# A change to a kernel

A Trainium2 kernel in Tile for eight cores. Each change is traced through the code before it is run; then its result is given, and at the end why.

## The inputs

From the reference program:

~~~python
kernel_name = 'mk_seq_postln_d1_jaxref_r8_254fb9'
_drawn_inputs = setup_float32
def setup_float32(seed: int=0):
    np.random.seed(seed)
    _w = jnp.asarray
    def _L0_attn_setup():
        import jax, jax.numpy as jnp
        import numpy as np
        NUM_HEADS = 16
        HIDDEN = 128
        HEAD = HIDDEN // NUM_HEADS
        key = jax.random.key(0)
        k1, k2 = jax.random.split(key)
        embeddings = jax.random.normal(k1, (4, 256, HIDDEN), dtype=jnp.float32)
        w_qkv = jax.random.normal(k2, (HIDDEN, 3 * HIDDEN), dtype=jnp.float32) * (1.0 / np.sqrt(HIDDEN))
        return {'embeddings': embeddings, 'w_qkv': w_qkv}
    _L0_attn_in = _L0_attn_setup()
    def _L0_ffn_setup():
        import jax, jax.numpy as jnp
        import numpy as np
        B, S, D = (2, 64, 128)
        E, K, I = (16, 8, 128)
        I_SH = 128
        ROUTE_SCALE = 2.826
        key = jax.random.key(0)
        ks = jax.random.split(key, 8)
        s = 0.02
        return {'x': jax.random.normal(ks[0], (B, S, D), dtype=jnp.float32), 'gate_w': jax.random.normal(ks[1], (E, D), dtype=jnp.float32) * s, 'expert_bias': jnp.zeros((E,), dtype=jnp.float32), 'w_gate': jax.random.normal(ks[2], (E, I, D), dtype=jnp.float32) * s, 'w_up': jax.random.normal(ks[3], (E, I, D), dtype=jnp.float32) * s, 'w_down': jax.random.normal(ks[4], (E, D, I), dtype=jnp.float32) * s, 'shared_gate_w': jax.random.normal(ks[5], (I_SH, D), dtype=jnp.float32) * s, 'shared_up_w': jax.random.normal(ks[6], (I_SH, D), dtype=jnp.float32) * s, 'shared_down_w': jax.random.normal(ks[7], (D, I_SH), dtype=jnp.float32) * s}
    _L0_ffn_in = _L0_ffn_setup()
    _d = {'L0_attn_embeddings': _L0_attn_in['embeddings'], 'L0_attn_w_qkv': _L0_attn_in['w_qkv'], 'L0_ffn_gate_w': _L0_ffn_in['gate_w'], 'L0_ffn_expert_bias': _L0_ffn_in['expert_bias'], 'L0_ffn_w_gate': _L0_ffn_in['w_gate'], 'L0_ffn_w_up': _L0_ffn_in['w_up'], 'L0_ffn_w_down': _L0_ffn_in['w_down'], 'L0_ffn_shared_gate_w': _L0_ffn_in['shared_gate_w'], 'L0_ffn_shared_up_w': _L0_ffn_in['shared_up_w'], 'L0_ffn_shared_down_w': _L0_ffn_in['shared_down_w']}
    _x0 = _d['L0_attn_embeddings']
    _d['L0_attn_embeddings'] = jax.random.normal(jax.random.fold_in(jax.random.key(0), 1), (8, 512, 128), dtype=_x0.dtype)
    del _x0
    return _d
def setup_float32(seed=0):
    import zlib
    import numpy as np
    out = dict(_drawn_inputs(seed))
    spreads = {'L0_ffn_expert_bias': (0.0, 0.8)}
    factors = {'L0_ffn_gate_w': 8.0,
     'L0_ffn_w_gate': 8.0,
     'L0_ffn_w_up': 8.0,
     'L0_ffn_w_down': 8.0,
     'L0_ffn_shared_gate_w': 8.0,
     'L0_ffn_shared_up_w': 8.0,
     'L0_ffn_shared_down_w': 8.0}
    for name, (base, spread) in spreads.items():
        noise = np.random.default_rng([zlib.crc32(name.encode()), seed]).standard_normal(out[name].shape)
        drawn = base * np.exp(spread * noise) if base else spread * noise
        out[name] = jnp.asarray(drawn.astype(out[name].dtype))
    for name, factor in factors.items():
        out[name] = (out[name] * factor).astype(out[name].dtype)
    return out
def setup_inputs():
    return {k: jnp.asarray(v).astype(jnp.bfloat16) for k, v in setup_float32(0).items()}
~~~

## The kernel

This version passes the check below.

~~~python
from contextlib import ExitStack
import numpy as np
import concourse.bass as bass
import concourse.tile as tile
from concourse import mybir
BF = mybir.dt.bfloat16
F32 = mybir.dt.float32
ALU = mybir.AluOpType
ACTF = mybir.ActivationFunctionType
D = 128
NB = 4
H = 16
HD = 8
E = 16
NT = 32
SCALE = 1.0 / float(np.sqrt(128.0))
ROUTE_SCALE = 2.826
EPS = 1e-5
LIM = 10.0
SENDS = ((0, 1), (2,), (3,))
UP_PLAN = (
    ((13, 0, 4), (15, 4, 2), (16, 6, 2), (17, 8, 2), (18, 10, 2), (19, 12, 2), (20, 14, 2)),
    ((21, 0, 4), (23, 4, 2), (24, 6, 2), (25, 8, 4), (26, 12, 4)),
    ((28, 0, 4), (29, 4, 4), (30, 8, 4), (31, 12, 4)),
)
EVAC_PLAN = ((13, 17, 18, 20), (21, 25, 26, 27), (28, 29, 30, 31))
def input_shard_spec():
    return {"L0_attn_embeddings": (("core_a", "core_b", "hbm"), None, None)}
def kernel(tc, ins, outs):
    nc = tc.nc
    x_in = ins["L0_attn_embeddings"]
    out = outs[0]
    with (
        tc.sbuf_pool(name="const", bufs=1) as cp,
        tc.sbuf_pool(name="work", bufs=2) as wp,
        tc.sbuf_pool(name="pexp", bufs=4) as pp,
        tc.psum_pool(name="psS", bufs=2) as psS,
        tc.psum_pool(name="psC", bufs=1) as psC,
        tc.psum_pool(name="psM", bufs=3) as psM,
        tc.tile_pool(name="dram", bufs=1, space=bass.MemoryType.DRAM) as dp,
        ExitStack() as order,
    ):
        order.enter_context(tc.manual_schedule())
        xT = cp.tile([128, 512], BF, name="xT")
        nc.sync.dma_start_transpose(out=xT[:], in_=x_in[0, :, :])
        wqkv = cp.tile([128, 3 * D], BF, name="wqkv")
        nc.scalar.dma_start(out=wqkv[:], in_=ins["L0_attn_w_qkv"][:, :])
        mask_np = np.zeros((128, 2 * H), np.float32)
        for p in range(128):
            mask_np[p, p // HD] = LIM
            mask_np[p, H + p // HD] = -LIM
        mask_t = nc.inline_tensor(mask_np, name="hmask")
        mask = cp.tile([128, 2 * H], F32, name="mask")
        nc.scalar.dma_start(out=mask[:], in_=mask_t[:, :])
        nc.scalar.preload_act_table_set("exp_and_others")
        x_tok = cp.tile([128, NB, D], BF, name="x_tok")
        gw = cp.tile([16, D], BF, name="gw")
        ebias16 = cp.tile([128, E], BF, name="ebias16")
        wT = {nm: cp.tile([128, E + 1, 128], BF, name="wT" + nm) for nm in "ugd"}
        for nm, key, skey in (
            ("u", "L0_ffn_w_up", "L0_ffn_shared_up_w"),
            ("g", "L0_ffn_w_gate", "L0_ffn_shared_gate_w"),
            ("d", "L0_ffn_w_down", "L0_ffn_shared_down_w"),
        ):
            nc.sync.dma_start_transpose(
                out=wT[nm][:, 0:E, :].rearrange("p e i -> p (e i)"),
                in_=ins[key][:, :, :].rearrange("e i d -> (e i) d"),
            )
            nc.sync.dma_start_transpose(out=wT[nm][:, E, :], in_=ins[skey][:, :])
            if nm == "u":
                nc.sync.dma_start(out=x_tok[:, 0:2, :], in_=x_in[0, 0:256, :].rearrange("(p b) d -> p b d", b=2))
                nc.sync.dma_start(out=x_tok[:, 2:4, :], in_=x_in[0, 256:512, :].rearrange("(b p) d -> p b d", p=128))
                nc.sync.dma_start(out=gw[:], in_=ins["L0_ffn_gate_w"][:, :])
                nc.sync.dma_start(out=ebias16[:], in_=ins["L0_ffn_expert_bias"][:].partition_broadcast(128))
        zt = cp.tile([128, 128], BF, name="zt")
        nc.vector.memset(zt[:], 0.0)
        idf = cp.tile([128, 128], F32, name="idf")
        idb = cp.tile([128, 128], BF, name="idb")
        mhalf = cp.tile([128, 1], F32, name="mhalf")
        nc.gpsimd.memset(idf[:], 1.0)
        nc.gpsimd.affine_select(
            out=idf[:], in_=idf[:], pattern=[[-1, 128]], compare_op=ALU.is_equal,
            fill=0.0, base=0, channel_multiplier=1,
        )
        nc.vector.tensor_copy(out=idb[:], in_=idf[:])
        nc.vector.memset(mhalf[:], -0.5)
        vaug = cp.tile([128, NB, H, HD + 1], BF, name="vaug")
        nc.vector.memset(vaug[:], 1.0)
        warm = psM.tile([128, 128], F32, tag="m", name="warm")
        def warmup(n):
            for i in range(n):
                nc.tensor.matmul(warm[:], lhsT=zt[:], rhs=zt[:], start=True, stop=True)
        warmup(24)
        xT01 = xT[:, 0:256].rearrange("p (t b) -> p b t", b=2)
        q_ps = psM.tile([128, 128], F32, tag="m", name="q_ps")
        nc.tensor.matmul(q_ps[:], lhsT=wqkv[:, 0:D], rhs=xT01[:, 0, :], start=True, stop=True)
        k_ps = psS.tile([128, 512], F32, tag="S", name="k_ps")
        nc.tensor.matmul(k_ps[:], lhsT=wqkv[:, D:2 * D], rhs=xT[:], start=True, stop=True)
        k2_ps = psS.tile([128, 512], F32, tag="S", name="k2_ps")
        nc.tensor.matmul(k2_ps[:], lhsT=wqkv[:, D:2 * D], rhs=xT[:], start=True, stop=True)
        q2_ps = psM.tile([128, 384], F32, tag="m", name="q2_ps")
        nc.tensor.matmul(q2_ps[:, 0:128], lhsT=wqkv[:, 0:D], rhs=xT01[:, 1, :], start=True, stop=True)
        nc.tensor.matmul(q2_ps[:, 128:384], lhsT=wqkv[:, 0:D], rhs=xT[:, 256:512], start=True, stop=True)
        warmup(5)
        v_ps = psM.tile([128, NB, D], F32, tag="m", name="v_ps")
        def emit_v():
            for b in range(NB):
                nc.tensor.matmul(
                    v_ps[:, b, :], lhsT=xT[:, b * 128:(b + 1) * 128], rhs=wqkv[:, 2 * D:3 * D], start=True, stop=True
                )
        kT = cp.tile([128, 512], BF, name="kT")
        qT = cp.tile([128, 512], BF, name="qT")
        kTm = [cp.tile([128, 512], BF, name=f"kTm{h}") for h in range(H)]
        def clip(dst, src):
            nc.vector.tensor_scalar(dst, src, LIM, -LIM, ALU.min, ALU.max)
        def kmask(h, src=None, eng=None):
            (eng or nc.vector).tensor_scalar(
                kTm[h][:], (kT if src is None else src)[:], mask[:, h:h + 1], mask[:, H + h:H + h + 1], ALU.min, ALU.max
            )
        clip(qT[:, 0:128], q_ps[:])
        kmask(0, k_ps)
        nc.scalar.activation(kT[:], k2_ps[:], ACTF.Copy)
        kmask(1)
        gwT = cp.tile([128, 16], F32, name="gwT")
        ebias = cp.tile([128, E], F32, name="ebias")
        x1 = [cp.tile([128, D], F32, name=f"x1_{b}") for b in range(NB)]
        x1T = cp.tile([128, 512], BF, name="x1T")
        uc = [cp.tile([128, E, 128], BF, name=f"uc{b}") for b in range(3)]
        us = {b: cp.tile([128, E, 128], BF, name=f"us{b}") for b in range(3)}
        cb = [cp.tile([128, E, 128], BF, name=f"cb{b}") for b in range(2)]
        widths = [len(g) * D + (2 if 0 in g else 0) for g in SENDS]
        mine = [cp.tile([128, w], BF, name=f"mine{k}") for k, w in enumerate(widths)]
        every = [cp.tile([128, 8, w], BF, name=f"every{k}") for k, w in enumerate(widths)]
        amax = cp.tile([128, 2], F32, name="amax")
        ones = cp.tile([128, 1], BF, name="ones")
        nc.gpsimd.memset(ones[:], 1.0)
        cdram = dp.tile([2, E, 128], BF, name="cdram")
        S_tiles, P_tiles, ctxs = {}, {}, {}
        def emit_S(n, gap=0):
            b, t = divmod(n, 8)
            S = psS.tile([128, 2, NB, 128], F32, tag="S", name="S")
            S_tiles[n] = S
            for ii in range(2):
                for kb in range(NB):
                    nc.tensor.matmul(
                        S[:, ii, kb, :], lhsT=kTm[2 * t + ii][:, kb * 128:(kb + 1) * 128],
                        rhs=qT[:, b * 128:(b + 1) * 128], start=True, stop=True,
                    )
                if ii == 0 and gap < 0:
                    emit_v()
        def emit_exp(n):
            P = pp.tile([128, 2, NB, 128], BF, tag="P", name="P")
            P_tiles[n] = P
            if n == 0:
                for ii in range(2):
                    nc.scalar.activation(P[:, ii, :, :], S_tiles[n][:, ii, :, :], ACTF.Exp, scale=SCALE)
            else:
                nc.scalar.activation(P[:], S_tiles[n][:], ACTF.Exp, scale=SCALE)
        def emit_ctx(n):
            b, t = divmod(n, 8)
            if t == 0:
                ctxs[b] = psC.tile([128, H, HD + 1], F32, tag="c", name="ctx")
            P = P_tiles.pop(n)
            for ii in range(2):
                for kb in range(NB):
                    nc.tensor.matmul(
                        ctxs[b][:, 2 * t + ii, :], lhsT=P[:, ii, kb, :], rhs=vaug[:, kb, 2 * t + ii, :],
                        start=(t == 0 and ii == 0 and kb == 0),
                        stop=(t == 7 and ii == 1 and kb == NB - 1),
                        skip_group_check=True,
                    )
        st_ = {}
        def rstd_of(mv):
            ve = wp.tile([128, 1], F32, tag="ve", name="ve")
            nc.gpsimd.tensor_scalar(ve[:], mv[:, 1:2], EPS, None, ALU.add)
            r = wp.tile([128, 1], F32, tag="r", name="rstd")
            nc.gpsimd.tensor_tensor(r[:], ve[:], mhalf[:], ALU.pow)
            return r
        between = {}
        def ln1_ops(b):
            ctx = ctxs[b]
            rec = wp.tile([128, H], F32, tag="rec", name="rec")
            at = wp.tile([128, H, HD], F32, tag="at", name="at")
            y = wp.tile([128, D], F32, tag="y", name="y")
            st = wp.tile([128, 6], F32, tag="st", name="st")
            mv = wp.tile([128, 2], F32, tag="mv", name="mv")
            yield nc.vector.reciprocal(rec[:], ctx[:, :, HD])
            yield nc.vector.tensor_tensor(
                at[:], ctx[:, :, 0:HD], rec[:].unsqueeze(2).broadcast_to([128, H, HD]), ALU.mult
            )
            for f in between.pop(b, ()):
                f()
            yield nc.vector.tensor_tensor(y[:], at[:].rearrange("p h d -> p (h d)"), x_tok[:, b, :], ALU.add)
            yield nc.vector.bn_stats(st[:], y[:])
            yield nc.vector.bn_aggr(mv[:], st[:])
            st_[b] = dict(y=y, mv=mv, r=rstd_of(mv))
        def ln1_a(b):
            for _ in ln1_ops(b):
                pass
        def alternate(*chains):
            live = list(chains)
            while live:
                for c in list(live):
                    if next(c, live) is live:
                        live.remove(c)
        def ln1_b(b):
            s = st_[b]
            nc.vector.tensor_scalar(x1[b][:], s["y"][:], s["mv"][:, 0:1], s["r"][:], ALU.subtract, ALU.mult)
        def ln1_c(b, warm=0):
            xp = psM.tile([128, 128], F32, tag="m", name="xp")
            for i in range(warm):
                nc.tensor.matmul(xp[:], lhsT=zt[:], rhs=zt[:], start=True, stop=True)
            nc.tensor.transpose(xp[:], x1[b][:], idf[:])
            x1Tf = wp.tile([128, 128], F32, tag="x1Tf", name="x1Tf")
            nc.vector.tensor_copy(out=x1T[:, b * 128:(b + 1) * 128], in_=xp[:])
            nc.vector.tensor_copy(out=x1Tf[:], in_=xp[:])
            st_[b]["x1Tf"] = x1Tf
        def gate_a(b):
            gp = psM.tile([128, E], F32, tag="m", name="gp")
            nc.tensor.matmul(gp[:], lhsT=st_[b]["x1Tf"][:], rhs=gwT[:], start=True, stop=True)
            st_[b]["gp"] = gp
        def gate_b(b, silu, part=None):
            if part != 1:
                gp = st_[b]["gp"]
                ex = wp.tile([128, E], F32, tag="ex", name="ex")
                e1 = wp.tile([128, E], F32, tag="e1", name="e1")
                if not silu:
                    gm = wp.tile([128, E], F32, tag="gm", name="gm")
                    nc.vector.tensor_scalar(gm[:], gp[:], -80.0, None, ALU.max)
                    st_[b]["gm"] = gm
                else:
                    nc.vector.tensor_scalar_add(e1[:], gp[:], 1e-12)
                    nc.scalar.activation(ex[:], e1[:], ACTF.Silu)
                st_[b]["ex"], st_[b]["e1"] = ex, e1
                if part == 0:
                    return
            for _ in gate_ops(b, silu):
                pass
        def gate_exp(b):
            nc.scalar.activation(st_[b]["ex"][:], st_[b]["gm"][:], ACTF.Exp, scale=-1.0)
        def gate_ops(b, silu, g=None):
            g = g or st_[b]
            ex, e1 = g["ex"], g["e1"]
            s = wp.tile([128, E], F32, tag="s", name="s")
            sel = wp.tile([128, E], F32, tag="sel", name="sel")
            m8 = wp.tile([128, 8], F32, tag="m8", name="m8")
            rep = wp.tile([128, E], F32, tag="rep", name="rep")
            w = wp.tile([128, E], F32, tag="w", name="w")
            sw = wp.tile([128, 1], F32, tag="sw", name="sw")
            rs = wp.tile([128, 1], F32, tag="rs", name="rs")
            c = wp.tile([128, E], BF, tag="c", name="c")
            if not silu:
                yield nc.vector.tensor_scalar_add(e1[:], ex[:], 1.0)
                yield nc.vector.reciprocal(s[:], e1[:])
            else:
                rg = wp.tile([128, E], F32, tag="rg", name="rg")
                yield nc.vector.reciprocal(rg[:], e1[:])
                yield nc.vector.tensor_tensor(s[:], ex[:], rg[:], ALU.mult)
            yield nc.vector.tensor_tensor(sel[:], s[:], ebias[:], ALU.add)
            yield nc.vector.max(m8[:], sel[:])
            yield nc.vector.match_replace(rep[:], m8[:], sel[:], -3.0e38)
            yield nc.vector.scalar_tensor_tensor(w[:], rep[:], -2.9e38, s[:], ALU.is_lt, ALU.mult, accum_out=sw[:])
            yield nc.vector.reciprocal(rs[:], sw[:])
            yield nc.vector.tensor_scalar(c[:], w[:], rs[:], ROUTE_SCALE, ALU.mult, ALU.mult)
            g["c"] = c
        def gate_dma(b):
            ct = psM.tile([16, 128], BF, tag="m", name="ct")
            nc.tensor.transpose(ct[:], st_[b]["c"][:], idb[:])
            cT = wp.tile([16, 128], BF, tag="cT", name="cT")
            nc.vector.tensor_copy(out=cT[:], in_=ct[:])
            nc.sync.dma_start(out=cdram[b, :, :], in_=cT[:])
            nc.sync.dma_start(
                out=cb[b][:], in_=cdram[b, :, :].rearrange("e t -> (e t)").partition_broadcast(128)
            )
        def gate_pe(b, half):
            cbp = psM.tile([128, 8, 128], BF, tag="m", name="cbp")
            c = st_[b]["c"]
            for i in range(8):
                e = 8 * half + i
                nc.tensor.transpose(cbp[:, i, :], c[:, e:e + 1].broadcast_to([128, 128]), idb[:])
            return cbp
        def up_mm(b, e0, n, pool, tag):
            ps = pool.tile([128, n, 128], F32, tag=tag, name="u_ps")
            for i in range(n):
                nc.tensor.matmul(
                    ps[:, i, :], lhsT=wT["u"][:, e0 + i, :], rhs=x1T[:, b * 128:(b + 1) * 128], start=True, stop=True
                )
            return ps
        up_cur = {}
        def up_mms(b, e0, n):
            if e0 % 4 == 0:
                up_cur[b, e0 // 4] = psM.tile([128, 4, 128], F32, tag="m", name="u_ps")
            ps = up_cur[b, e0 // 4]
            for i in range(n):
                nc.tensor.matmul(
                    ps[:, e0 % 4 + i, :], lhsT=wT["u"][:, e0 + i, :], rhs=x1T[:, b * 128:(b + 1) * 128],
                    start=True, stop=True,
                )
        def up_evac(b, k):
            nc.vector.tensor_copy(out=us[b][:, 4 * k:4 * k + 4, :], in_=up_cur[b, k][:])
        def ucmul(b, half, eng):
            r = slice(8 * half, 8 * half + 8)
            eng.tensor_tensor(uc[b][:, r, :], us[b][:, r, :], cb[b][:, r, :], ALU.mult)
        def gwt():
            gw_ps = psM.tile([128, 16], BF, tag="m", name="gw_ps")
            nc.tensor.transpose(gw_ps[:], gw[:], idb[0:16, 0:16])
            nc.vector.tensor_copy(out=gwT[:], in_=gw_ps[:])
            nc.vector.tensor_copy(out=ebias[:], in_=ebias16[:])
        mid = {n: [] for n in range(NT)}
        post = {n: [] for n in range(NT)}
        def qk_range():
            nc.vector.tensor_reduce(amax[:, 0:1], qT[:], mybir.AxisListType.X, ALU.max, apply_absolute_value=True)
            nc.vector.tensor_reduce(amax[:, 1:2], kT[:], mybir.AxisListType.X, ALU.max, apply_absolute_value=True)
            worst = cp.tile([128, 1], F32, name="worst")
            nc.vector.tensor_tensor(worst[:], amax[:, 0:1], amax[:, 1:2], ALU.max)
            w0 = len(SENDS[0]) * D
            nc.vector.tensor_scalar(mine[0][:, w0:w0 + 2], worst[:].broadcast_to([128, 2]), LIM, None, ALU.is_lt)
        post[0].append(lambda: clip(qT[:, 128:512], q2_ps[:]))
        post[6].append(gwt)
        post[7].append(qk_range)
        for b in range(3):
            n0, late = 8 * (b + 1), int(b < 2)
            post[n0].append(lambda b=b: ln1_a(b))
            post[n0 + 2].append(lambda b=b: ln1_b(b))
            (mid[n0 + 4] if late else post[n0 + 3]).append(lambda b=b: ln1_c(b))
            mid[n0 + 4 + late].append(lambda b=b: gate_a(b))
            post[n0 + 4 + late].append(lambda b=b: gate_b(b, False, part=0))
            post[n0 + 5 + late].append(lambda b=b: gate_exp(b))
            if b < 2:
                post[n0 + 5 + late].append(lambda b=b: [None for _ in gate_ops(b, False)])
        for b, plan in enumerate(UP_PLAN):
            for n, e0, ne in plan:
                post[n].insert(0, lambda b=b, e0=e0, ne=ne: up_mms(b, e0, ne))
        for b, plan in enumerate(EVAC_PLAN):
            for k, n in enumerate(plan):
                post[n].append(lambda b=b, k=k: up_evac(b, k))
        post[22].append(lambda: ucmul(0, 0, nc.gpsimd))
        post[25].append(lambda: ucmul(0, 1, nc.gpsimd))
        post[29].append(lambda: ucmul(1, 1, nc.gpsimd))
        for b in range(2):
            between[b + 1] = [lambda b=b: gate_dma(b)]
        g2_ops = []
        def gate2_start():
            g2_ops.append(gate_ops(2, False))
            for _ in range(4):
                next(g2_ops[0])
        post[30].append(gate2_start)
        FF = [(b, e0) for b in range(NB) for e0 in (0, 8)]
        g_t, sg_t, h_t, y_t = {}, {}, {}, {}
        def emit_g(m):
            b, e0 = FF[m]
            g = psS.tile([128, 8, 128], F32, tag="S", name="g")
            for i in range(8):
                nc.tensor.matmul(g[:, i, :], lhsT=wT["g"][:, e0 + i, :], rhs=x1T[:, b * 128:(b + 1) * 128], start=True, stop=True)
            g_t[m] = g
        def emit_silu(m):
            sg = wp.tile([128, 8, 128], BF, tag="sg8", name="sg", bufs=4)
            nc.scalar.activation(sg[:], g_t[m][:], ACTF.Silu)
            sg_t[m] = sg
        def emit_h(m, eng):
            b, e0 = FF[m]
            h = wp.tile([128, 8, 128], BF, tag="h8", name="h", bufs=4)
            eng.tensor_tensor(h[:], sg_t[m][:], uc[b][:, e0:e0 + 8, :], ALU.mult)
            h_t[m] = h
        def emit_res(b):
            nc.tensor.matmul(y_t[b], lhsT=idf[:], rhs=x1[b][:], start=(b == 0), stop=False, skip_group_check=True)
        def emit_d(m):
            b, e0 = FF[m]
            for i in range(8):
                nc.tensor.matmul(
                    y_t[b], lhsT=h_t[m][:, i, :], rhs=wT["d"][:, e0 + i, :], start=False, stop=(m == 7 and i == 7),
                    skip_group_check=True,
                )
        hs = cp.tile([128, 512], BF, name="hs")
        def emit_ds(b):
            nc.tensor.matmul(
                y_t[b], lhsT=hs[:, b * 128:(b + 1) * 128], rhs=wT["d"][:, E, :], start=False, stop=False,
                skip_group_check=True,
            )
        def shared_mm(nm):
            ps = psM.tile([128, 512], F32, tag="m", name="s_ps")
            nc.tensor.matmul(ps[:], lhsT=wT[nm][:, E, :], rhs=x1T[:], start=True, stop=True)
            return ps
        def ln2(b):
            z = y_t[b]
            st = wp.tile([128, 6], F32, tag="st", name="st2")
            nc.vector.bn_stats(st[:], z[:])
            mv = wp.tile([128, 2], F32, tag="mv", name="mv2")
            nc.vector.bn_aggr(mv[:], st[:])
            r = rstd_of(mv)
            st_[b] = dict(mv=mv, r=r)
            if b < 3:
                nmr = wp.tile([128, 1], F32, tag="nmr", name="nmr")
                nc.gpsimd.tensor_scalar(nmr[:], mv[:, 0:1], r[:], -1.0, ALU.mult, ALU.mult)
                st_[b]["nmr"] = nmr
        def ln2_b(b):
            k = [i for i, g in enumerate(SENDS) if b in g][0]
            j = SENDS[k].index(b)
            dst = mine[k][:, j * D:(j + 1) * D]
            if b < 3:
                nc.scalar.activation(dst, y_t[b][:], ACTF.Identity, bias=st_[b]["nmr"][:], scale=st_[b]["r"][:])
            else:
                nc.vector.tensor_scalar(dst, y_t[b][:], st_[b]["mv"][:, 0:1], st_[b]["r"][:], ALU.subtract, ALU.mult)
        emit_S(0, gap=-1)
        for n in range(NT):
            emit_exp(n)
            if n == 0:
                for h in range(2, 6):
                    kmask(h)
                nc.vector.tensor_copy(
                    out=vaug[:, :, :, 0:HD], in_=v_ps[:].rearrange("p b (h d) -> p b h d", h=H)
                )
                for h in range(6, H):
                    kmask(h)
            if n + 1 < NT:
                emit_S(n + 1)
            else:
                emit_g(0)
            for f in mid[n]:
                f()
            if n >= 1:
                emit_ctx(n - 1)
            for f in post[n]:
                f()
        sgs = cp.tile([128, 512], BF, name="sgs")
        def cmul2(half, p):
            r = slice(8 * half, 8 * half + 8)
            nc.vector.tensor_tensor(uc[2][:, r, :], us[2][:, r, :], p[:], ALU.mult)
        sharing = ExitStack()
        def open_share(dst):
            return sharing.enter_context(
                tc.collective(
                    replica_groups=[list(range(8))], shared_outs=[e[:] for e in dst], sems=len(SENDS)
                )
            )
        def send(cc, dst, k):
            inc = cc.remote_dma_broadcast_einops(
                dst[k][:], mine[k][:], remote_sem=cc.sems[k], repeat="R p f -> S p R f"
            )
            cc.wait_inc(cc.sems[k], inc, acquire=[dst[k][:]])
        def store(src, k, engs):
            g = SENDS[k]
            n = 8 // len(engs)
            for i, eng in enumerate(engs):
                rs = slice(n * i, n * i + n)
                if k == 0:
                    dst = out[rs, 0:256, :].rearrange("r (p b) d -> p r (b d)", b=2)
                else:
                    dst = out[rs, 128 * g[0]:128 * g[0] + 128, :].rearrange("r p d -> p r d")
                eng.dma_start(out=dst, in_=src[k][:, rs, 0:len(g) * D])
        emit_ctx(NT - 1)
        emit_g(1)
        alternate(ln1_ops(3), g2_ops[0])
        emit_silu(0)
        emit_silu(1)
        xp = psM.tile([128, 128], F32, tag="m", name="xp")
        Y = psC.tile([128, NB, D], F32, tag="c", name="Y")
        for b in range(NB):
            y_t[b] = Y[:, b, :]
        for b in range(3):
            emit_res(b)
        for i in range(6):
            nc.tensor.matmul(xp[:], lhsT=zt[:], rhs=zt[:], start=True, stop=True)
        c2 = [gate_pe(2, 0), gate_pe(2, 1)]
        ucmul(1, 0, nc.vector)
        ln1_b(3)
        cmul2(0, c2[0])
        emit_g(2)
        emit_silu(2)
        emit_h(0, nc.gpsimd)
        nc.tensor.transpose(xp[:], x1[3][:], idf[:])
        x1Tf = wp.tile([128, 128], F32, tag="x1Tf", name="x1Tf")
        nc.vector.tensor_copy(out=x1T[:, 384:512], in_=xp[:])
        nc.vector.tensor_copy(out=x1Tf[:], in_=xp[:])
        st_[3]["x1Tf"] = x1Tf
        emit_g(3)
        emit_silu(3)
        gate_a(3)
        cmul2(1, c2[1])
        gate_b(3, True, part=0)
        emit_h(1, nc.vector)
        g3 = gate_ops(3, True)
        next(g3)
        emit_g(4)
        emit_silu(4)
        emit_h(2, nc.gpsimd)
        emit_g(5)
        gs, uss = shared_mm("g"), shared_mm("u")
        emit_res(3)
        emit_h(3, nc.vector)
        next(g3)
        next(g3)
        emit_silu(5)
        nc.scalar.activation(sgs[:], gs[:], ACTF.Silu)
        emit_d(1)
        emit_g(6)
        emit_h(4, nc.vector)
        next(g3)
        next(g3)
        emit_silu(6)
        emit_d(0)
        emit_g(7)
        emit_h(5, nc.vector)
        next(g3)
        next(g3)
        emit_silu(7)
        u3 = [up_mm(3, 0, 8, psS, "S")]
        nc.vector.tensor_tensor(hs[:], sgs[:], uss[:], ALU.mult)
        for _ in g3:
            pass
        c3 = [gate_pe(3, 0)]
        emit_ds(0)
        emit_ds(1)
        emit_d(3)
        emit_d(2)
        c3.append(gate_pe(3, 1))
        ln2(0)
        hp = [wp.tile([128, 8, 128], BF, tag="hp", name="hp") for k in range(2)]
        u3.append(up_mm(3, 8, 8, psS, "S"))
        u3hi = wp.tile([128, 8, 128], BF, tag="u3hi", name="u3hi")
        nc.scalar.activation(u3hi[:], u3[1][:], ACTF.Copy)
        nc.vector.tensor_tensor(hp[0][:], sg_t[6][:], u3[0][:], ALU.mult)
        ln2_b(0)
        ln2(1)
        ln2_b(1)
        cc = open_share(every)
        send(cc, every, 0)
        def h3(k):
            h = wp.tile([128, 8, 128], BF, tag="h8", name="h", bufs=4)
            nc.vector.tensor_tensor(h[:], hp[k][:], c3[k][:], ALU.mult)
            h_t[6 + k] = h
        h3(0)
        emit_ds(2)
        emit_ds(3)
        emit_d(4)
        emit_d(5)
        nc.vector.tensor_tensor(hp[1][:], sg_t[7][:], u3hi[:], ALU.mult)
        h3(1)
        ln2(2)
        ln2_b(2)
        emit_d(6)
        emit_d(7)
        send(cc, every, 1)
        ln2(3)
        ln2_b(3)
        send(cc, every, 2)
        sharing.close()
        store(every, 0, (nc.sync,))
        store(every, 1, (nc.sync,))
        store(every, 2, (nc.sync, nc.scalar))
        fl_ps = psM.tile([1, 8], F32, tag="m", name="fl_ps")
        nc.tensor.matmul(fl_ps[:], lhsT=ones[:], rhs=every[0][:, :, widths[0] - 2], start=True, stop=True)
        fl = cp.tile([1, 1], mybir.dt.int32, name="fl")
        with nc.allow_low_precision("a count of at most 1024"):
            nc.vector.tensor_reduce(fl[:], fl_ps[:], mybir.AxisListType.X, ALU.add)
        n_safe = nc.values_load(fl[0:1, 0:1], min_val=0, max_val=1024)
        order.close()
        def exact_ctx(b):
            ctxs[b] = psC.tile([128, H, HD + 1], F32, tag="c", name="ctx")
            for h in range(H):
                S = psS.tile([128, 512], F32, tag="S", name="Sx")
                nc.tensor.matmul(S[:], lhsT=qT[:, b * 128:(b + 1) * 128], rhs=kTm[h][:], start=True, stop=True)
                mx = wp.tile([128, 1], F32, tag="mx", name="mx")
                nc.vector.tensor_reduce(mx[:], S[:], mybir.AxisListType.X, ALU.max)
                nm = wp.tile([128, 1], F32, tag="nm", name="nm")
                nc.vector.tensor_scalar(nm[:], mx[:], -SCALE, None, ALU.mult)
                P = pp.tile([128, 512], BF, tag="Px", name="Px")
                nc.scalar.activation(P[:], S[:], ACTF.Exp, bias=nm[:], scale=SCALE)
                pt = psM.tile([128, NB, 128], BF, tag="m", name="pt")
                for kb in range(NB):
                    nc.tensor.transpose(pt[:, kb, :], P[:, kb * 128:(kb + 1) * 128], idb[:])
                PT = pp.tile([128, NB, 128], BF, tag="PT", name="PT")
                nc.vector.tensor_copy(out=PT[:], in_=pt[:])
                for kb in range(NB):
                    nc.tensor.matmul(
                        ctxs[b][:, h, :], lhsT=PT[:, kb, :], rhs=vaug[:, kb, h, :],
                        start=(h == 0 and kb == 0), stop=(h == H - 1 and kb == NB - 1), skip_group_check=True,
                    )
        def exact_ffn(b):
            y_t[b] = psC.tile([128, D], F32, tag="c", name="yp")
            rhs = x1T[:, b * 128:(b + 1) * 128]
            nc.tensor.matmul(y_t[b][:], lhsT=idf[:], rhs=x1[b][:], start=True, stop=False)
            for e in range(E + 1):
                gu = psS.tile([128, 2, 128], F32, tag="S", name="gu")
                nc.tensor.matmul(gu[:, 0, :], lhsT=wT["g"][:, e, :], rhs=rhs, start=True, stop=True)
                nc.tensor.matmul(gu[:, 1, :], lhsT=wT["u"][:, e, :], rhs=rhs, start=True, stop=True)
                sg = wp.tile([128, 128], BF, tag="sgx", name="sgx")
                nc.scalar.activation(sg[:], gu[:, 0, :], ACTF.Silu)
                hx = wp.tile([128, 128], BF, tag="hx", name="hx")
                nc.vector.tensor_tensor(hx[:], sg[:], gu[:, 1, :], ALU.mult)
                if e < E:
                    cbx = psM.tile([128, 128], BF, tag="m", name="cbx")
                    nc.tensor.transpose(cbx[:], st_[b]["c"][:, e:e + 1].broadcast_to([128, 128]), idb[:])
                    hc = wp.tile([128, 128], BF, tag="hcx", name="hcx")
                    nc.vector.tensor_tensor(hc[:], hx[:], cbx[:], ALU.mult)
                    hx = hc
                nc.tensor.matmul(y_t[b][:], lhsT=hx[:], rhs=wT["d"][:, e, :], start=False, stop=(e == E))
        with tc.If(n_safe != 1024):
            p_ps = psS.tile([128, 512], F32, tag="S", name="p_ps")
            for b in range(2):
                nc.tensor.matmul(p_ps[:, b * 128:(b + 1) * 128], lhsT=wqkv[:, 0:D], rhs=xT01[:, b, :], start=True, stop=True)
            nc.tensor.matmul(p_ps[:, 256:512], lhsT=wqkv[:, 0:D], rhs=xT[:, 256:512], start=True, stop=True)
            nc.vector.tensor_copy(out=qT[:], in_=p_ps[:])
            for h in range(H):
                nc.vector.tensor_scalar(kTm[h][:], kT[:], mask[:, h:h + 1], 1.0 / LIM, ALU.mult, ALU.mult)
            for b in range(NB):
                exact_ctx(b)
                ln1_a(b)
                ln1_b(b)
                ln1_c(b)
                gate_a(b)
                gate_b(b, False, part=0)
                gate_exp(b)
                gate_b(b, False, part=1)
                exact_ffn(b)
                ln2(b)
                ln2_b(b)
            again = [cp.tile([128, 8, w], BF, name=f"again{k}") for k, w in enumerate(widths)]
            cc = open_share(again)
            for k in range(len(SENDS)):
                send(cc, again, k)
            sharing.close()
            for k in range(len(SENDS)):
                store(again, k, (nc.sync,))
~~~

## The check

Each version is built for the chip and then run in the instruction-level simulator with its race detector on. The run must end, and the outputs must be finite and agree with the reference within bounds. A version can fail by a data race, a semaphore race, a deadlock, NaN or inf, wrong values, a read of memory that it has not written, or a refusal by the build. The simulator fills memory that was never written with NaN and refuses most reads of bytes that still belong to an earlier tile. Tile gives a tile its slot at its first write; tiles of one tag take their slots in the order in which the code first writes them, while other ready work may be reordered; a deadlock over slots is found when the kernel is built.

## Change 1, to the kernel above

~~~diff
--- before.py
+++ after.py
@@ -21,7 +21,7 @@
 UP_PLAN = (
     ((13, 0, 4), (15, 4, 2), (16, 6, 2), (17, 8, 2), (18, 10, 2), (19, 12, 2), (20, 14, 2)),
     ((21, 0, 4), (23, 4, 2), (24, 6, 2), (25, 8, 4), (26, 12, 4)),
-    ((28, 0, 4), (29, 4, 4), (30, 8, 4), (31, 12, 4)),
+    ((28, 0, 4), (29, 4, 4), (30, 8, 4)),
 )
 EVAC_PLAN = ((13, 17, 18, 20), (21, 25, 26, 27), (28, 29, 30, 31))
 def input_shard_spec():
@@ -340,11 +340,11 @@
         for b in range(2):
             between[b + 1] = [lambda b=b: gate_dma(b)]
         g2_ops = []
-        def gate2_start():
-            g2_ops.append(gate_ops(2, False))
-            for _ in range(4):
-                next(g2_ops[0])
-        post[30].append(gate2_start)
+        post[29].append(lambda: g2_ops.append(gate_ops(2, False)))
+        for n, k in ((29, 3), (30, 2), (31, 2)):
+            post[n].append(lambda k=k: [next(g2_ops[0]) for _ in range(k)])
+        mid[31].append(lambda: up_mms(2, 12, 4))
+        post[31].append(lambda: emit_g(0))
         FF = [(b, e0) for b in range(NB) for e0 in (0, 8)]
         g_t, sg_t, h_t, y_t = {}, {}, {}, {}
         def emit_g(m):
@@ -354,29 +354,26 @@
                 nc.tensor.matmul(g[:, i, :], lhsT=wT["g"][:, e0 + i, :], rhs=x1T[:, b * 128:(b + 1) * 128], start=True, stop=True)
             g_t[m] = g
         def emit_silu(m):
-            sg = wp.tile([128, 8, 128], BF, tag="sg8", name="sg", bufs=4)
+            sg = wp.tile([128, 8, 128], BF, tag="sg8", name="sg", bufs=8)
             nc.scalar.activation(sg[:], g_t[m][:], ACTF.Silu)
             sg_t[m] = sg
         def emit_h(m, eng):
             b, e0 = FF[m]
-            h = wp.tile([128, 8, 128], BF, tag="h8", name="h", bufs=4)
+            h = wp.tile([128, 8, 128], BF, tag="h8", name="h", bufs=8)
             eng.tensor_tensor(h[:], sg_t[m][:], uc[b][:, e0:e0 + 8, :], ALU.mult)
             h_t[m] = h
-        def emit_res(b):
-            nc.tensor.matmul(y_t[b], lhsT=idf[:], rhs=x1[b][:], start=(b == 0), stop=False, skip_group_check=True)
+        def emit_res(b, pool, tag):
+            y_t[b] = pool.tile([128, D], F32, tag=tag, name="yp")
+            nc.tensor.matmul(y_t[b][:], lhsT=idf[:], rhs=x1[b][:], start=True, stop=False)
         def emit_d(m):
             b, e0 = FF[m]
             for i in range(8):
                 nc.tensor.matmul(
-                    y_t[b], lhsT=h_t[m][:, i, :], rhs=wT["d"][:, e0 + i, :], start=False, stop=(m == 7 and i == 7),
-                    skip_group_check=True,
+                    y_t[b][:], lhsT=h_t[m][:, i, :], rhs=wT["d"][:, e0 + i, :], start=False, stop=(m % 2 == 1 and i == 7)
                 )
         hs = cp.tile([128, 512], BF, name="hs")
         def emit_ds(b):
-            nc.tensor.matmul(
-                y_t[b], lhsT=hs[:, b * 128:(b + 1) * 128], rhs=wT["d"][:, E, :], start=False, stop=False,
-                skip_group_check=True,
-            )
+            nc.tensor.matmul(y_t[b][:], lhsT=hs[:, b * 128:(b + 1) * 128], rhs=wT["d"][:, E, :], start=False, stop=False)
         def shared_mm(nm):
             ps = psM.tile([128, 512], F32, tag="m", name="s_ps")
             nc.tensor.matmul(ps[:], lhsT=wT[nm][:, E, :], rhs=x1T[:], start=True, stop=True)
@@ -414,8 +411,6 @@
                     kmask(h)
             if n + 1 < NT:
                 emit_S(n + 1)
-            else:
-                emit_g(0)
             for f in mid[n]:
                 f()
             if n >= 1:
@@ -450,32 +445,30 @@
                 eng.dma_start(out=dst, in_=src[k][:, rs, 0:len(g) * D])
         emit_ctx(NT - 1)
         emit_g(1)
-        alternate(ln1_ops(3), g2_ops[0])
+        for _ in g2_ops[0]:
+            pass
+        for _ in ln1_ops(3):
+            pass
         emit_silu(0)
         emit_silu(1)
-        xp = psM.tile([128, 128], F32, tag="m", name="xp")
-        Y = psC.tile([128, NB, D], F32, tag="c", name="Y")
-        for b in range(NB):
-            y_t[b] = Y[:, b, :]
-        for b in range(3):
-            emit_res(b)
-        for i in range(6):
-            nc.tensor.matmul(xp[:], lhsT=zt[:], rhs=zt[:], start=True, stop=True)
         c2 = [gate_pe(2, 0), gate_pe(2, 1)]
+        xg = psC.tile([128, 128 + E], F32, tag="c", name="xg")
+        for i in range(8):
+            nc.tensor.matmul(xg[:, 0:128], lhsT=zt[:], rhs=zt[:], start=True, stop=True)
         ucmul(1, 0, nc.vector)
+        cmul2(0, c2[0])
         ln1_b(3)
-        cmul2(0, c2[0])
         emit_g(2)
         emit_silu(2)
         emit_h(0, nc.gpsimd)
-        nc.tensor.transpose(xp[:], x1[3][:], idf[:])
+        nc.tensor.transpose(xg[:, 0:128], x1[3][:], idf[:])
         x1Tf = wp.tile([128, 128], F32, tag="x1Tf", name="x1Tf")
-        nc.vector.tensor_copy(out=x1T[:, 384:512], in_=xp[:])
-        nc.vector.tensor_copy(out=x1Tf[:], in_=xp[:])
-        st_[3]["x1Tf"] = x1Tf
+        nc.vector.tensor_copy(out=x1Tf[:], in_=xg[:, 0:128])
+        nc.vector.tensor_copy(out=x1T[:, 384:512], in_=xg[:, 0:128])
         emit_g(3)
         emit_silu(3)
-        gate_a(3)
+        nc.tensor.matmul(xg[:, 128:128 + E], lhsT=x1Tf[:], rhs=gwT[:], start=True, stop=True)
+        st_[3]["gp"] = xg[:, 128:128 + E]
         cmul2(1, c2[1])
         gate_b(3, True, part=0)
         emit_h(1, nc.vector)
@@ -484,61 +477,64 @@
         emit_g(4)
         emit_silu(4)
         emit_h(2, nc.gpsimd)
+        gs, uss = shared_mm("g"), shared_mm("u")
         emit_g(5)
-        gs, uss = shared_mm("g"), shared_mm("u")
-        emit_res(3)
         emit_h(3, nc.vector)
         next(g3)
         next(g3)
         emit_silu(5)
         nc.scalar.activation(sgs[:], gs[:], ACTF.Silu)
-        emit_d(1)
+        emit_res(0, psC, "c")
+        emit_d(0)
         emit_g(6)
-        emit_h(4, nc.vector)
         next(g3)
         next(g3)
         emit_silu(6)
-        emit_d(0)
+        emit_h(4, nc.gpsimd)
         emit_g(7)
+        emit_res(1, psM, "m")
         emit_h(5, nc.vector)
         next(g3)
         next(g3)
         emit_silu(7)
-        u3 = [up_mm(3, 0, 8, psS, "S")]
-        nc.vector.tensor_tensor(hs[:], sgs[:], uss[:], ALU.mult)
         for _ in g3:
             pass
+        nc.vector.tensor_tensor(hs[:], sgs[:], uss[:], ALU.mult)
+        u3 = [up_mm(3, 0, 8, psS, "S")]
+        emit_ds(0)
+        emit_d(1)
+        ln2(0)
+        emit_ds(1)
+        emit_d(2)
+        emit_d(3)
         c3 = [gate_pe(3, 0)]
-        emit_ds(0)
-        emit_ds(1)
-        emit_d(3)
-        emit_d(2)
-        c3.append(gate_pe(3, 1))
-        ln2(0)
         hp = [wp.tile([128, 8, 128], BF, tag="hp", name="hp") for k in range(2)]
         u3.append(up_mm(3, 8, 8, psS, "S"))
+        emit_res(3, psM, "m")
+        emit_ds(3)
+        ln2_b(0)
         u3hi = wp.tile([128, 8, 128], BF, tag="u3hi", name="u3hi")
         nc.scalar.activation(u3hi[:], u3[1][:], ACTF.Copy)
         nc.vector.tensor_tensor(hp[0][:], sg_t[6][:], u3[0][:], ALU.mult)
-        ln2_b(0)
         ln2(1)
         ln2_b(1)
+        c3.append(gate_pe(3, 1))
         cc = open_share(every)
         send(cc, every, 0)
         def h3(k):
-            h = wp.tile([128, 8, 128], BF, tag="h8", name="h", bufs=4)
+            h = wp.tile([128, 8, 128], BF, tag="h8", name="h", bufs=8)
             nc.vector.tensor_tensor(h[:], hp[k][:], c3[k][:], ALU.mult)
             h_t[6 + k] = h
-        h3(0)
+        emit_res(2, psC, "c")
         emit_ds(2)
-        emit_ds(3)
         emit_d(4)
         emit_d(5)
+        h3(0)
+        emit_d(6)
         nc.vector.tensor_tensor(hp[1][:], sg_t[7][:], u3hi[:], ALU.mult)
         h3(1)
         ln2(2)
         ln2_b(2)
-        emit_d(6)
         emit_d(7)
         send(cc, every, 1)
         ln2(3)
~~~

### Trace

1. Hunks, in order.
 - `UP_PLAN` loses `(31, 12, 4)` for block 2. That call returns as `mid[31].append(lambda: up_mms(2, 12, 4))`.
 - `gate2_start` becomes nexts of 3, 2, 2 at n=29, 30, 31. `emit_g(0)` moves to the end of `post[31]`.
 - `sg8` and `h8` go from 4 to 8 bufs.
 - `emit_res`, `emit_d`, `emit_ds` give each block its own `yp` tile, with `start=True` on the residual and stop at odd m.
 - `Y` and psM `xp` go. `xg` [128,144] F32 in psC holds the warmup, the transpose and the gate logits.
 - The tail is reordered: `emit_h(4)` to GpSimd, `y0` and `y2` in psC, `y1` and `y3` in psM, `gate_pe(3, 1)` after `ln2_b(1)`.

2. PSUM budget. `S` is 2·4·128·4 = 4096 B, two banks, times 2 bufs = 4 banks. psC is 1 and psM is 3, so 8. `yp` is 512 B and `xg` 576 B, each one bank. No growth.

3. Is the last up tile written before it is evacuated? `up_mms(2,12,4)` has `e0 % 4 == 0`, so it makes `up_cur[2, 3]` in mid[31]. `up_evac(2, 3)` runs in post[31]. Its slot comes from psM tiles evacuated at n=28 to 30. All 16 columns of `us[2]` are written before `cmul2`. Closed.

4. Gate generator 2. The non-silu path yields 8 times: add, reciprocal, sel, max, match_replace, w, rs, c. Nexts total 3+2+2 = 7. `for _ in g2_ops[0]: pass` issues the eighth and runs `g["c"] = c`, before `gate_pe(2, 0)` reads it. At n=29, `gate_exp(2)` was appended to post[29] by the earlier `for b in range(3)` loop, so `ex` is written before the first next. `st_[2]` exists from post[24]. Closed. `emit_g` and `FF` are looked up when the lambda runs, after both are defined.

5. psS order: S(30), S(31), g0, g1, g2 to g7, u3[0], u3[1]. g0 takes S(30)'s slot after exp(30), and g1 S(31)'s after exp(31). g(k) waits for silu(k-2): g2 follows silu(0), g7 follows silu(5), u3[0] silu(6), u3[1] silu(7). In each case the silu is emitted earlier, and as input it needs only an earlier PE tile. No cycle. g0 reads block 0 of `x1T`, written long before.

6. psC order: ctx3, xg, y0, y2. The first `xg` matmul waits for the two `ctx` reads of `ln1_ops(3)`, emitted before it. y0 waits for the last `xg` reader, `tensor_scalar_add(e1[:], gp[:], 1e-12)`, emitted in `gate_b(3, True, part=0)`. y2 waits for `ln2_b(0)` on ACT, which needs y0 complete: res(0), d(0), ds(0), d(1) all precede res(2) on PE. No wait points forward.

7. psM order: u(2,4)=A, u(2,8)=B, u(2,12)=C, c2[0]=A, c2[1]=B, gs=C, uss=A, y1=B, c3[0]=C, y3=A, c3[1]=B, then fl_ps.
 - gs needs evac(2,3), uss needs `cmul2(0)`, y1 needs `cmul2(1)`: all earlier on DVE.
 - c3[0] needs `sgs` on ACT, which needs only gs and earlier ACT work. y3 needs the `hs` multiply, which needs `sgs` and uss.
 - c3[1] needs `ln2_b(1)`. Could PE block itself? y1 is res(1), ds(1), d(2), d(3), all before `gate_pe(3, 1)`. ACT order is silu(7), `ln2_b(0)`, `u3hi`, `ln2_b(1)`; `u3hi` needs u3[1], which PE issues before c3[1]. DVE issues hp[0] and the `ln2(1)` statistics before `h3`, so it does not wait on c3[1] first. No cycle.

8. `xg` bank sharing. The order of the copies is swapped: `x1Tf` first, then `x1T`, both reading `xg[:, 0:128]`. The gate matmul writes `xg[:, 128:144]` and by data needs only `x1Tf`. Can it write the bank while DVE is still reading for `x1T`? The Trainium skill's PSUM page says a TensorE write and a VectorE read in one bank and quadrant raise a collision even at disjoint columns, so data order alone would not do. Both accesses are to one tile, and Tile serialises any same-bank pair of two engines within a tensor, at bank level rather than by columns. So the matmul, traced after the `x1T` copy, waits for it. `manual_schedule` sets order; nothing printed turns off that tracking. Closed by the bank rule.

9. Does the gate's `start=True` damage the transposed block? The same PSUM page says `first_mm` clears bits, not data, over the bank. No later matmul accumulates into `xg[:, 0:128]`. Closed. `gp[:]` is taken on an access pattern, a plain slice. The matmul's F32 operands are both in SBUF.

10. Accumulation groups. y0: res start, d(0), ds(0), d(1) stop at m=1. y1: res, ds(1), d(2), d(3) stop at m=3. y2: res, ds(2), d(4), d(5) stop. y3: res(3), ds(3), d(6), d(7) stop. Each sums the residual, 16 experts and the shared expert, in its own bank, so no `start` clears another open group. `ln2(b)` follows the stop in each case. y3 is open while y2 starts, but in another bank. Closed.

11. Operands of d. h(0), h(2) and h(4) on GpSimd, h(1), h(3), h(5) on DVE, h(6), h(7) from `h3`. h(4) reads `sg_t[4]` and `uc[2][:, 0:8]`, written by silu(4) and `cmul2(0)`, both SBUF, so GpSimd may read them. All precede the d that reads them: `h3(0)` is before d(6), `h3(1)` before d(7), `emit_h(5)` before d(5). With `h8` at 8 bufs the eight tiles never reuse a slot in the fast path.

12. Gate 3: the silu path yields 8 times. Nexts are 1+2+2+2 = 7, and `for _ in g3` finishes and sets `c` before `gate_pe(3, 0)`. `hs` moves after that, before `emit_ds(0)`. It is written before all reads.

13. Missing name: `st_[3]["x1Tf"]` is no longer set. The only reader is `gate_a`, now used for block 3 only inside the If, after `ln1_c` sets it. `st_[3]["gp"]` is set before `gate_b(3, ...)`. Inside the If, `exact_ffn` makes its own `yp`. Closed.

14. Small work tiles, bufs=2. `ln2(2)` takes the `mv`, `r`, `nmr` slots of `ln2(0)`; their last reader, `ln2_b(0)`, is emitted well before. `ln2(0)` and `ln2(1)` reuse ln1 slots whose readers `ln1_b(2)` and `ln1_b(3)` are past. Closed.

15. SBUF growth is 2·4·2048 = 16 KiB. Const tiles total about 93 KB (kTm 16 KB, uc and us 24 KB, wT 13 KB, cb 8 KB, every and again 16 KB, and the rest). `sg8` and `h8` are 32 KB, pexp 16 KB, other work about 15 KB. About 156 KB against 208 usable. Fits.

16. Sends: `mine[0]` is complete after `ln2_b(1)`, before `send(cc, every, 0)`; `ln2_b(2)` before send 1, `ln2_b(3)` before send 2. Semaphore use in `send` is not altered.

17. Weighing. No slot cycle, unwritten read or broken sum appears. The riskiest new access is the gate matmul into `xg[:, 128:128 + E]` while DVE still copies `x1T` from the same bank; the bank-level dependency within one tile orders it. The forecast is a pass, with leftover doubt on that access and on the tail's slot order.

Verdict before the run: it passes the check (chance of passing: 85 in 100).

### Result

The version passed the check.

## Why change 1 passed

A near version deadlocked:

~~~text
concourse.bass_interp.DeadlockException: Deadlock detected!
Tile h_1278 (needed by I-1279, InstTensorTensor from kernel.py::363) is waiting for a slot of tag 'h8' of pool 'work' (bufs=4); all of that tag's slots are held by h_1197, h_1220, h_1235, h_1265.
If the tiles on a line above must be live at the same time, raise bufs= for their tag or give some of them another tag.
Core 0, ins I-1280, InstTensorScalarPtr from kernel.py::262 deadlocked waiting for instruction I-1279, InstTensorTensor from kernel.py::363 to start in instruction I-1280
[cut]
~~~

From that version to this one:

~~~diff
--- before.py
+++ after.py
@@ -355,10 +355,10 @@
             g_t[m] = g
         def emit_silu(m):
-            sg = wp.tile([128, 8, 128], BF, tag="sg8", name="sg", bufs=4)
+            sg = wp.tile([128, 8, 128], BF, tag="sg8", name="sg", bufs=8)
             nc.scalar.activation(sg[:], g_t[m][:], ACTF.Silu)
             sg_t[m] = sg
         def emit_h(m, eng):
             b, e0 = FF[m]
-            h = wp.tile([128, 8, 128], BF, tag="h8", name="h", bufs=4)
+            h = wp.tile([128, 8, 128], BF, tag="h8", name="h", bufs=8)
             eng.tensor_tensor(h[:], sg_t[m][:], uc[b][:, e0:e0 + 8, :], ALU.mult)
             h_t[m] = h
@@ -523,5 +523,5 @@
         send(cc, every, 0)
         def h3(k):
-            h = wp.tile([128, 8, 128], BF, tag="h8", name="h", bufs=4)
+            h = wp.tile([128, 8, 128], BF, tag="h8", name="h", bufs=8)
             nc.vector.tensor_tensor(h[:], hp[k][:], c3[k][:], ALU.mult)
             h_t[6 + k] = h
~~~

The weakest place is `emit_h(5, nc.vector)` in the reordered tail; `bufs=8` on `h8` keeps it right.

The rule comes from the message: a tile's first write waits until its tag has a free slot. Counting ids in emission order puts h(1) to h(4) at h_1197, h_1220, h_1235 and h_1265, and h(5) at h_1278. I-1279 is then h(5)'s multiply. I-1280 is very likely the next `g3` operation on DVE, queued behind it.

With four slots h(0)'s was free, since `emit_d(0)` had been emitted, and h(4) took it. h(5) then needed h(1)'s slot, read last by `emit_d(1)`. On PE that follows `emit_ds(0)`, which reads `hs`. The `hs` multiply stands on DVE behind h(5). So DVE waits for PE and PE for DVE.

The kernel before the change held four slots safely: `emit_d(1)` and `emit_d(0)` both preceded `emit_h(5, nc.vector)` and needed no `hs`. Change 1 moved `emit_d(1)` behind `emit_ds(0)`.

Eight slots give h(0) to h(7) one each, so no h write waits for a d. `sg8` is not named by the message; whether it alone could stay at four was not run.

On a chip. No chip run of this version is shown, and a pass in the simulator leaves that open.

The trace in hindsight. The forecast was right. Step 11 decided it: "the eight tiles never reuse a slot in the fast path" recounts correctly, eight tiles in eight slots, though it does not follow what four slots would do.

Step 3 is loose, not false, in "psM tiles evacuated at n=28 to 30": `u_ps` for (2, 12) takes the slot of (2, 0), evacuated at n=28; the other two slots hold (2, 4) and (2, 8), evacuated at n=29 and n=30.

Step 14 is false in giving `mv` the "last reader, `ln2_b(0)`": for b < 3 that call reads `nmr` and `r`, and `mv` is last read by the `nmr` multiply inside `ln2(0)`. It closes all the same.

The pass settles the slot orders of steps 5 to 7 and step 8's `xg` order for the build and simulator.

To carry over. When a reordering puts a tile's last reader behind an instruction that waits for a later write on the engine filling that tag, count the tag's live tiles at each first write against `bufs`.
